# A change to a kernel

A Trainium2 kernel in raw Bass. Each change is traced through the code before it is run; then its result is given, and at the end why.

## The inputs

From the reference program:

~~~python
kernel_name = 'mk_cond_seq_d2_seqx_r4_04b5e0'
~~~

The reference program's inputs, by name, type and shape:

~~~text
x: float32 [2, 1024, 256]
cond_1024: float32 [2, 256]
mask_BxS_bk1: bool [2, 1024]
L0_cond_qkv_w: float32 [768, 256]
L0_cond_qkv_b: float32 [768]
L0_cond_proj_w: float32 [256, 256]
L0_cond_proj_b: float32 [256]
L0_cond_fc1_w: float32 [1024, 256]
L0_cond_fc1_b: float32 [1024]
L0_cond_fc2_w: float32 [256, 1024]
L0_cond_fc2_b: float32 [256]
L0_cond_ada_w: float32 [1536, 256]
L0_cond_ada_b: float32 [1536]
L1_cond_ln_g: float32 [256]
L1_cond_ln_b: float32 [256]
L1_cond_Wg: float32 [256, 256]
L1_cond_bg: float32 [256]
L1_cond_Wb: float32 [256, 256]
L1_cond_bb: float32 [256]
L1_cond_Wqkv: float32 [768, 256]
L1_cond_bqkv: float32 [768]
L1_cond_Wp: float32 [256, 256]
L1_cond_bp: float32 [256]
L1_cond_W1: float32 [1024, 256]
L1_cond_b1: float32 [1024]
L1_cond_W2: float32 [256, 1024]
L1_cond_b2: float32 [256]
~~~

## The kernel

This version passes the check below. Parts that the changes do not touch are left out, as marked.

~~~python
from contextlib import ExitStack
import concourse.bass as bass
from concourse import mybir
ALU = mybir.AluOpType
ACT = mybir.ActivationFunctionType
AX = mybir.AxisListType
F32 = mybir.dt.float32
BF16 = mybir.dt.bfloat16
U8 = mybir.dt.uint8
P = 128
B, N, C = 2, 1024, 256
H, HD = 16, 16
MLP = 4 * C
TT = N // P
CC = C // P
HG = 4
GROUPS = H // HG
QW = 512
QH = N // QW
TQ = QW // P
KT = N // P
ITEMS = GROUPS * QH
FC = MLP // P
TB = 4
BW = N // TB
LAYERS = 2
UNITS = LAYERS * B
EPS = (1e-6, 1e-5)
MASKED = -float(2 ** 30)
PARTS_Q = (0, 0, 0, 1, 1, 2)
PARTS_K = (0, 1, 2, 0, 1, 0)
ROW_MASK = len(PARTS_Q) * HD
ROW_MAX = ROW_MASK + 1
ROWS = ROW_MAX + 3
VW = HD + 1
CW = 32
SLOTS = 3
COLS = dict(qk0=0, qk1=4, fc1=8, mod=16, lng=28, lnb=30)
NCOLS = 32
ROWV = ("v0", "v1", "proj0", "proj1", "fc2", "gate_msa", "gate_mlp", "gamma", "beta", "ln_g", "ln_b")
def schedule():
    plan = [("mod",)] + [("rows", b, k) for b in range(B) for k in range(4)]
    def norm(u, k):
        plan.append(("stats", u, k))
        for th in range(2):
            plan.append(("xn", u, k, th))
            plan.extend(("lnT", u, k, th, cc) for cc in range(CC))
    def scores_max(u, i, s):
        plan.extend(("smax", u, i, 4 * s + k) for k in range(4))
        if s == 7:
            plan.append(("neg", u, i))
            plan.append(("mrow", u, i))
    for u in range(UNITS):
        layer = u // B
        norm(u, 0)
        plan.extend(("qk", u, j) for j in (0, 1, 4, 5, 2, 3, 6, 7))
        plan.append(("bias_in", u, 0))
        plan.extend(("v", u, t) for t in range(TT))
        for i in range(2):
            for s in range(8):
                scores_max(u, i, s)
        for i in range(ITEMS):
            for s in range(8):
                plan.append(("st", u, i, s, 0))
                plan.append(("st", u, i, s, 1))
                if i + 2 < ITEMS:
                    plan.append(("smax", u, i + 2, 4 * s))
                plan.append(("st", u, i, s, 2))
                plan.append(("st", u, i, s, 3))
                if i + 2 < ITEMS:
                    plan.append(("smax", u, i + 2, 4 * s + 1))
                if s > 0:
                    plan.append(("pv", u, i, s - 1))
                elif i > 0:
                    plan.append(("pv", u, i - 1, 7))
                    plan.append(("evac", u, i - 1))
                if i + 2 < ITEMS:
                    plan.append(("smax", u, i + 2, 4 * s + 2))
                    plan.append(("smax", u, i + 2, 4 * s + 3))
                if s == 1 and i > 0:
                    plan.append(("oT", u, i - 1))
                if s == 7 and i + 2 < ITEMS:
                    plan.append(("neg", u, i + 2))
                if s == 2 and 0 < i and i + 1 < ITEMS:
                    plan.append(("mrow", u, i + 1))
        plan.append(("pv", u, ITEMS - 1, 7))
        plan.append(("evac", u, ITEMS - 1))
        plan.append(("oT", u, ITEMS - 1))
        plan.extend(("opT", u, th, cc) for th in range(2) for cc in range(CC))
        plan.extend(("proj", u, t) for t in range(TT))
        if layer == 0:
            norm(u, 1)
            plan.append(("bias_in", u, 1))
            for tb in range(TB):
                plan.extend(("fc1", u, tb, f) for f in range(FC // 2))
                plan.extend(("fc2", u, tb, t) for t in range(2))
        else:
            plan.append(("stats", u, 1))
            plan.extend(("fin", u, t) for t in range(TT))
    fixed = []
    for e in plan:
        fixed.append(e)
    return fixed
def taker(e):
    kind = e[0]
    if kind in ("mod", "rows", "v", "oT", "proj", "fc2"):
        return "dve"
    if kind == "qk":
        return "dve" if e[1] // B == 0 and e[2] < 4 else "act"
    if kind in ("lnT", "mrow", "opT", "fc1"):
        return "act"
    return None
def build(nc, x, cT, mask, adaT, WgT, WbT, qkvT0, qkvT1, projT0, projT1, fc1T, fc2T, cols, rows, out):
    plan = schedule()
    jobs, taken = {}, {"dve": 0, "act": 0}
# ... lines 116 to 121 left out
    def count(kind, *before):
        n = 0
        for e in plan:
            if e[0] == kind:
                n += 1
                if e == (kind, *before):
                    return n
        raise ValueError((kind, before))
    counts = {}
# ... lines 131 to 133 left out
        counts[e] = seen[e[0]]
    scratch = nc.dram_tensor("qk_parts", (2, 2, 3, C, N), BF16, kind="Internal").ap()
    mask_rows = nc.dram_tensor("mask_rows", (3, 2, N), BF16, kind="Internal").ap()
    with ExitStack() as ctx:
        def sb(name, shape, dt=F32):
            return ctx.enter_context(nc.sbuf_tensor(name, shape, dt))
        def bank(name):
            return ctx.enter_context(nc.psum_tensor(name, [P, 512], F32))
        def sem(name):
            return ctx.enter_context(nc.semaphore(name))
        xs = sb("xs", [P, B * TT, C])
        xn = sb("xn", [P, 4, C])
        stat = sb("stat", [P, TT, 6])
        mv = sb("mv", [P, TT, 2])
        rstd = sb("rstd", [P, 2, TT])
        power = sb("power", [P, TT])
# ... lines 150 to 159 left out
        mrow = sb("mrow", [3 * HG, 2, QW], BF16)
# ... lines 161 to 163 left out
        oT = sb("oT", [P, CC, N])
        tmp = sb("tmp", [P, 2, C])
        ge = sb("ge", [P, FC, BW])
        wqkv = [sb(f"wqkv{i}", [P, CC, 3 * C]) for i in range(LAYERS)]
        wproj = [sb(f"wproj{i}", [P, CC, C]) for i in range(LAYERS)]
        wfc1 = sb("wfc1", [P, CC, MLP])
        wfc2 = sb("wfc2", [P, FC, C])
        col = sb("col", [P, NCOLS])
        row = sb("row", [P, len(ROWV), C])
        gate = sb("gate", [P, B, 4, C])
# ... lines 174 to 191 left out
        A = [bank(f"A{i}") for i in range(3)]
        acc = bank("acc")
        M = [bank(f"M{i}") for i in range(2)]
        J = [bank(f"J{i}") for i in range(2)]
# ... lines 196 to 209 left out
        job_full = sem("job_full")
        job_act = sem("job_act")
        job_dve = sem("job_dve")
# ... lines 213 to 216 left out
        rstd_done = sem("rstd_done")
        xn_done = sem("xn_done")
        biased = sem("biased")
# ... lines 220 to 224 left out
        pv_done = sem("pv_done")
# ... lines 226 to 228 left out
        neg_done = sem("neg_done")
        mpart_done = sem("mpart_done")
        mrow_in = [sem(f"mrow_in{i}") for i in range(2)]
        fin_x = sem("fin_x")
        fin_out = sem("fin_out")
        s_out = [sem(f"s_out{k}") for k in range(4)]
        block = ctx.enter_context(nc.Block())
        def slot(u, g):
            return (u * GROUPS + g) % SLOTS
        def loads(u, g):
            return (u * GROUPS + g) // SLOTS + 1
        def item(u, i):
            return u * ITEMS + i
        def wait_bank(eng, e):
            n = jobs[e][0]
            if n >= 2:
                _, w, c = jobs[order[n - 2]]
                eng.wait_ge(job_out[w], c)
            return J[n % 2]
        def job_ready(eng, e):
            eng.wait_ge(job_full, jobs[e][0] + 1)
            return J[jobs[e][0] % 2]
        def job_taken(eng, e):
            _, w, c = jobs[e]
            eng.wait_ge(job_out[w], c)
        LOADS = 2 * len(PARTS_Q) + 2
        @block.sync
        def _(sp):
# ... lines 257 to 265 left out
            def store_parts(u, j):
                n = counts[("qk", u, j)]
                sp.wait_ge(parts_done, n)
                if u >= 2 and j == 0:
                    for g in range(GROUPS):
                        sp.wait_ge(loaded[slot(u - 2, g)], 16 * LOADS * loads(u - 2, g))
                side, cc, th = j // 4, j // 2 % 2, j % 2
                dst = scratch[u % 2, side, :, cc * P:(cc + 1) * P, th * 512:(th + 1) * 512]
                sp.dma_start(dst.rearrange("r c n -> c r n"), parts[:, (n - 1) % 2, :, :]).then_inc(stored[(n - 1) % 2], 16)
            def load_group(u, g):
                s = slot(u, g)
                jn = counts[("qk", u, 5 if g < 2 else 7)]
                for k in range(2):
                    sp.wait_ge(stored[k], 16 * (jn // 2))
                n = u * GROUPS + g
                if n >= SLOTS:
                    pu, pg = divmod(n - SLOTS, GROUPS)
                    sp.wait_ge(st_full, counts[("st", pu, 2 * pg + 1, 7, 3)])
                    sp.wait_ge(mx_full, counts[("smax", pu, 2 * pg + 1, 31)])
                rows_h = slice(g * HG * HD, (g + 1) * HG * HD)
                for dst, side, which in ((qs[s], 0, PARTS_Q), (ks[s], 1, PARTS_K)):
                    for r, part in enumerate(which):
                        sp.dma_start(dst[r * HD:(r + 1) * HD, :, :],
                                     scratch[u % 2, side, part, rows_h, :].rearrange("(h d) n -> d h n", d=HD)).then_inc(loaded[s], 16)
                kind = u if u < B else 2
                for side, dst in enumerate((qs[s], ks[s])):
                    sp.dma_start(dst[ROW_MASK:ROW_MASK + 1, :, :],
                                 mask_rows[kind:kind + 1, side:side + 1, :].to_broadcast([1, HG, N])).then_inc(loaded[s], 16)
            def put_max(u, i):
                e = ("mrow", u, i)
                job_taken(sp, e)
                s, qh = slot(u, i // 2), i % 2
                k = item(u, i) % 2
                for part in range(3):
                    sp.dma_start(qs[s][ROW_MAX + part:ROW_MAX + part + 1, :, qh * QW:(qh + 1) * QW],
                                 mrow[part * HG:(part + 1) * HG, k, :]).then_inc(mrow_in[k], 16)
            sp.wait_ge(s_mask, 1)
            sp.dma_start(mask_rows, mk).then_inc(s_mrows, 16)
            sp.wait_ge(s_mrows, 16)
            sp.wait_ge(s_ones, SLOTS)
            for e in plan:
                if e[0] == "qk":
                    store_parts(e[1], e[2])
                    if e[2] == 5:
                        load_group(e[1], 0)
                        load_group(e[1], 1)
                    if e[2] == 7:
                        load_group(e[1], 2)
                elif e[0] == "mrow":
                    put_max(e[1], e[2])
                elif e[0] == "fin":
                    _, u, t = e
                    sp.wait_ge(fin_x, counts[e])
                    sp.dma_start(out[u % B, t * P:(t + 1) * P, :], xn[:, t % 4, :]).then_inc(s_out[t % 4], 16)
                elif e[0] == "st" and e[2:] == (2, 0, 0):
                    load_group(e[1], 3)
            for k in range(4):
                sp.wait_ge(s_out[k], 16 * B * TT // 4)
        @block.tensor
        def _(pe):
            def mod():
                pe.wait_ge(s_dve0, 1)
                pe.wait_ge(s_ada, 48)
                bank_ = wait_bank(pe, ("mod",))
                chunks = [(wada, sc, m) for m in (0, 1, 2, 3, 6, 7, 8, 9)] + [(wg, cs, 0), (wg, cs, 1), (wb, cs, 0), (wb, cs, 1)]
                for n, (w, v, m) in enumerate(chunks):
                    for k in range(CC):
                        mm = pe.matmul(bank_[:, n * B:(n + 1) * B], w[:, k, m * P:(m + 1) * P], v[:, k, :],
                                       start=(k == 0), stop=(k == CC - 1))
                mm.then_inc(job_full, 1)
            def rows_(b, n):
                bank_ = wait_bank(pe, ("rows", b, n))
                w, v = ((wada[:, :, 2 * C:3 * C], scB), (wada[:, :, 5 * C:6 * C], scB), (wg, cB), (wb, cB))[n]
                for k in range(CC):
                    mm = pe.matmul(bank_[:, 0:C], v[:, k, b, :], w[:, k, :], start=(k == 0), stop=(k == CC - 1))
                mm.then_inc(job_full, 1)
            def lnT(e):
                _, u, k, th, cc = e
                bank_ = wait_bank(pe, e)
                pe.wait_ge(xn_done, 4 * counts[("xn", u, k, th)])
                for t in range(4):
                    mm = pe.transpose(bank_[:, t * P:(t + 1) * P], xn[:, t, cc * P:(cc + 1) * P], idf[:, :])
                mm.then_inc(job_full, 1)
            def qk(e):
                _, u, j = e
                side, cc, th = j // 4, j // 2 % 2, j % 2
                bank_ = wait_bank(pe, e)
                pe.wait_ge(s_w[f"qkv{u // B}"], 16)
                job_taken(pe, ("lnT", u, 0, th, CC - 1))
                for k in range(CC):
                    mm = pe.matmul(bank_[:, :], wqkv[u // B][:, k, side * C + cc * P:side * C + (cc + 1) * P],
                                   hT[:, k, th * 512:(th + 1) * 512], start=(k == 0), stop=(k == CC - 1))
                mm.then_inc(job_full, 1)
            def v(e):
                _, u, t = e
                bank_ = wait_bank(pe, e)
                for k in range(CC):
                    mm = pe.matmul(bank_[:, 0:C], hT[:, k, t * P:(t + 1) * P], wqkv[u // B][:, k, 2 * C:3 * C],
                                   start=(k == 0), stop=(k == CC - 1))
                mm.then_inc(job_full, 1)
            def smax(e):
                _, u, i, m = e
                n = counts[e]
                h, qt, kh = m // 8, m // 2 % 4, m % 2
                s, q0 = slot(u, i // 2), (i % 2) * QW + qt * P
                if m == 0:
                    pe.wait_ge(loaded[s], 16 * LOADS * loads(u, i // 2))
                if n > 2:
                    pe.wait_ge(mx_out, n - 2)
                pe.matmul(M[(n - 1) % 2][:, :], qs[s][0:ROW_MAX, h, q0:q0 + P], ks[s][0:ROW_MAX, h, kh * 512:(kh + 1) * 512],
                          start=True, stop=True).then_inc(mx_full, 1)
            def mrow_(e):
                bank_ = wait_bank(pe, e)
                k = item(e[1], e[2]) % 2
                pe.wait_ge(mpart_done, item(e[1], e[2]) + 1)
                for t in range(TQ):
                    mm = pe.matmul(bank_[0:3 * HG, t * P:(t + 1) * P],
                                   mpart[:, k, :, :].rearrange("p r (h t) -> p (r h) t", t=TQ)[:, :, t], idb[:, :],
                                   start=True, stop=True)
                mm.then_inc(job_full, 1)
            def st(e):
                _, u, i, s, h = e
                n = counts[e]
                sl, q0 = slot(u, i // 2), (i % 2) * QW
                if s == 0 and h == 0:
                    k = item(u, i)
                    pe.wait_ge(mrow_in[k % 2], 48 * (k // 2 + 1))
                if n > 3:
                    pe.wait_ge(exp_done, n - 3)
                pe.matmul(A[(n - 1) % 3][:, :], ks[sl][0:ROWS, h, s * P:(s + 1) * P], qs[sl][0:ROWS, h, q0:q0 + QW],
                          start=True, stop=True).then_inc(st_full, 1)
            def pv(e):
                _, u, i, s = e
                n = counts[e]
                pe.wait_ge(exp_done, HG * n)
                if s == 0:
                    if item(u, i) > 0:
                        pe.wait_ge(acc_out, item(u, i))
                    else:
                        pe.wait_ge(s_acc, 1)
                    if i == 0:
                        job_taken(pe, ("v", u, TT - 1))
                for h in range(HG):
                    mm = pe.matmul(acc[h * CW:h * CW + VW, :], va[:, s, (i // 2) * HG + h, :], prob[:, (n - 1) % 2, h, :],
                                   start=(s == 0), stop=(s == KT - 1), skip_group_check=True)
                mm.then_inc(pv_done, 1)
            def oT_(e):
                bank_ = wait_bank(pe, e)
                n = item(e[1], e[2])
                pe.wait_ge(acc_out, n + 1)
                for t in range(TQ):
                    mm = pe.transpose(bank_[:, t * P:(t + 1) * P], oraw[:, n % 2, t * P:(t + 1) * P], idf[:, :])
                mm.then_inc(job_full, 1)
            def opT(e):
                _, u, th, cc = e
                bank_ = wait_bank(pe, e)
                job_taken(pe, ("oT", u, ITEMS - 1))
                for t in range(4):
                    mm = pe.transpose(bank_[:, t * P:(t + 1) * P], otok[:, 4 * th + t, cc * P:(cc + 1) * P], idf[:, :])
                mm.then_inc(job_full, 1)
            def proj(e):
                _, u, t = e
                bank_ = wait_bank(pe, e)
                pe.wait_ge(s_w[f"proj{u // B}"], 16)
                job_taken(pe, ("opT", u, t // 4, CC - 1))
                for k in range(CC):
                    mm = pe.matmul(bank_[:, 0:C], oT[:, k, t * P:(t + 1) * P], wproj[u // B][:, k, :],
                                   start=(k == 0), stop=(k == CC - 1))
                mm.then_inc(job_full, 1)
            def fc1(e):
                _, u, tb, f2 = e
                bank_ = wait_bank(pe, e)
                pe.wait_ge(s_w["fc1"], 16)
                job_taken(pe, ("lnT", u, 1, tb // 2, CC - 1))
                for f in range(2):
                    for k in range(CC):
                        c0 = (2 * f2 + f) * P
                        mm = pe.matmul(bank_[:, f * BW:(f + 1) * BW], wfc1[:, k, c0:c0 + P], hT[:, k, tb * BW:(tb + 1) * BW],
                                       start=(k == 0), stop=(k == CC - 1))
                mm.then_inc(job_full, 1)
            def fc2(e):
                _, u, tb, t = e
                bank_ = wait_bank(pe, e)
                pe.wait_ge(s_w["fc2"], 16)
                job_taken(pe, ("fc1", u, tb, FC // 2 - 1))
                for f in range(FC):
                    mm = pe.matmul(bank_[:, 0:C], ge[:, f, t * P:(t + 1) * P], wfc2[:, f, :], start=(f == 0), stop=(f == FC - 1))
                mm.then_inc(job_full, 1)
            pe.wait_ge(s_id, 2)
            does = dict(lnT=lnT, qk=qk, v=v, smax=smax, mrow=mrow_, st=st, pv=pv, oT=oT_, opT=opT, proj=proj, fc1=fc1, fc2=fc2)
# ... lines 456 to 463 left out
        def _(act):
# ... lines 465 to 471 left out
            def lnT(e):
                _, u, k, th, cc = e
                if u == 0 and k == 0:
                    act.wait_ge(s_modc, 1)
                if u < B:
                    a, b_ = modc[:, 4 * k + 2 + cc, u % B:u % B + 1], modc[:, 4 * k + cc, u % B:u % B + 1]
                else:
                    a, b_ = l1c[:, cc, u % B:u % B + 1], l1c[:, 2 + cc, u % B:u % B + 1]
                bank_ = job_ready(act, e)
                act.activation(hT[:, cc, th * 512:(th + 1) * 512], bank_[:, :], ACT.Identity, bias=b_, scale=a).then_inc(job_act, 1)
            def qk(e):
                _, u, j = e
                n = counts[e]
                side, cc = j // 4, j // 2 % 2
                c0 = COLS[f"qk{u // B}"] + 2 * side + cc
                bank_ = job_ready(act, e)
                if n > 2:
                    act.wait_ge(parts_done, n - 2)
                act.activation(qf[:, (n - 1) % 2, :], bank_[:, :], ACT.Identity, bias=col[:, c0:c0 + 1]).then_inc(job_act, 1)
            def mrow_(e):
                k = item(e[1], e[2])
                bank_ = job_ready(act, e)
                if k >= 2:
                    act.wait_ge(mrow_in[k % 2], 48 * (k // 2))
                act.activation(mrow[:, k % 2, :], bank_[0:3 * HG, :], ACT.Identity).then_inc(job_act, 1)
            def st(e):
                _, u, i, s, h = e
                n = counts[e]
                step = (n - 1) // HG
                act.wait_ge(st_full, n)
                if step >= 2:
                    act.wait_ge(pv_done, step - 1)
                act.activation(prob[:, step % 2, h, :], A[(n - 1) % 3][:, :], ACT.Exp).then_inc(exp_done, 1)
            def evac(e):
                n = item(e[1], e[2])
                act.wait_ge(pv_done, KT * (n + 1))
                if n >= 2:
                    job_taken(act, ("oT", *divmod(n - 2, ITEMS)))
                act.activation(oraw[:, n % 2, :], acc[:, :], ACT.Identity).then_inc(acc_out, 1)
            def opT(e):
                _, u, th, cc = e
                bank_ = job_ready(act, e)
                act.activation(oT[:, cc, th * 512:(th + 1) * 512], bank_[:, :], ACT.Identity).then_inc(job_act, 1)
            def fc1(e):
                _, u, tb, f2 = e
                bank_ = job_ready(act, e)
                if u == 0 and tb == 0 and f2 == 0:
                    act.wait_ge(s_rows, 1)
                if tb > 0:
                    act.wait_ge(job_full, jobs[("fc2", u, tb - 1, 1)][0] + 1)
                c0 = COLS["fc1"] + 2 * f2
                act.activation(ge[:, 2 * f2, :], bank_[:, 0:BW], ACT.Gelu_apprx_tanh, bias=col[:, c0:c0 + 1])
                act.activation(ge[:, 2 * f2 + 1, :], bank_[:, BW:2 * BW], ACT.Gelu_apprx_tanh, bias=col[:, c0 + 1:c0 + 2]).then_inc(job_act, 1)
            does = dict(lnT=lnT, mrow=mrow_, st=st, evac=evac, opT=opT, fc1=fc1)
            for e in plan:
                if e[0] in does:
                    does[e[0]](e)
# ... lines 529 to 531 left out
        def _(dve):
            own = [0]
            def link(ins):
                own[0] += 1
                ins.then_inc(dve_self, 1)
                dve.wait_ge(dve_self, own[0])
            R = {n: row[:, k, :] for k, n in enumerate(ROWV)}
# ... lines 539 to 550 left out
            def mod():
                bank_ = job_ready(dve, ("mod",))
                bias = col[:, COLS["mod"]:COLS["mod"] + 12].rearrange("p (n o) -> p n o", o=1).to_broadcast([P, 12, B])
                own[0] += 0
                dve.tensor_tensor(modc[:, :, :], bank_[:, 0:12 * B].rearrange("p (n b) -> p n b", b=B), bias, ALU.add).then_inc(job_dve, 1)
                dve.wait_ge(job_dve, jobs[("mod",)][2])
                link(dve.tensor_scalar(modc[:, 2:4, :], modc[:, 2:4, :], 1.0, None, ALU.add))
                link(dve.tensor_scalar(modc[:, 6:8, :], modc[:, 6:8, :], 1.0, None, ALU.add))
                for cc in range(CC):
                    g, b_ = (col[:, COLS[n] + cc:COLS[n] + cc + 1] for n in ("lng", "lnb"))
                    dve.tensor_scalar(l1c[:, cc, :], modc[:, 8 + cc, :], g, None, ALU.mult)
                    link(dve.tensor_scalar(l1c[:, 2 + cc, :], modc[:, 8 + cc, :], b_, None, ALU.mult))
                dve.tensor_tensor(l1c[:, 2:4, :], l1c[:, 2:4, :], modc[:, 10:12, :], ALU.add).then_inc(s_modc, 1)
            def rows_(b, n):
                e = ("rows", b, n)
                bank_ = job_ready(dve, e)
                name = ("gate_msa", "gate_mlp", "gamma", "beta")[n]
                dve.tensor_tensor(gate[:, b, n, :], bank_[:, 0:C], R[name], ALU.add).then_inc(job_dve, 1)
                dve.wait_ge(job_dve, jobs[e][2])
                if n < 2:
                    link(dve.tensor_tensor(gbias[:, b, n, :], gate[:, b, n, :], R[("proj0", "fc2")[n]], ALU.mult))
                if n == 3:
                    link(dve.tensor_tensor(tmp[:, 0, :], gate[:, b, 2, :], R["ln_b"], ALU.mult))
                    link(dve.tensor_tensor(gate[:, b, 3, :], gate[:, b, 3, :], tmp[:, 0, :], ALU.add))
                    i = dve.tensor_tensor(gate[:, b, 2, :], gate[:, b, 2, :], R["ln_g"], ALU.mult)
                    link(i)
                    if b == B - 1:
                        dve.memset(rec[:, :, :, :], 0.0).then_inc(s_rows, 1)
            def stats(e):
                _, u, k = e
                b = u % B
                if k == 0 and u < B:
                    dve.wait_ge(s_x[b], 16)
                if k == 1 or u >= B:
                    pass
                for t in range(TT):
                    i = dve.bn_stats(stat[:, t, :], xs[:, b * TT + t, :])
                link(i)
                for t in range(TT):
                    i = dve.bn_aggr(mv[:, t, :], stat[:, t, :])
                i.then_inc(stats_done, 1)
                dve.wait_ge(stats_done, counts[e])
            def xn_(e):
                _, u, k, th = e
                dve.wait_ge(rstd_done, counts[("stats", u, k)])
                n = counts[e]
                if th == 1:
                    dve.wait_ge(job_full, jobs[("lnT", u, k, 0, CC - 1)][0] + 1)
                elif n > 2:
                    prev = [p for p in plan[:plan.index(e)] if p[0] == "lnT"][-1]
                    dve.wait_ge(job_full, jobs[prev][0] + 1)
                if th == 0 and (before := sum(p[0] == "fin" for p in plan[:plan.index(e)])):
                    for k4 in range(4):
                        dve.wait_ge(s_out[k4], 16 * before // 4)
                for t in range(4):
                    tt = 4 * th + t
                    dve.tensor_scalar(xn[:, t, :], xs[:, (u % B) * TT + tt, :], mv[:, tt, 0:1], rstd[:, 1, tt:tt + 1],
                                      ALU.subtract, ALU.mult).then_inc(xn_done, 1)
            def qk(e):
                _, u, j = e
                n = counts[e]
                cc, th = j // 2 % 2, j % 2
                c0 = COLS["qk0"] + cc
                bank_ = job_ready(dve, e)
                if n > 2:
                    dve.wait_ge(parts_done, n - 2)
                dve.scalar_tensor_tensor(out=qf[:, (n - 1) % 2, :], in0=bank_[:, :], scalar=col[:, c0:c0 + 1],
                                         in1=vq[:, u, th * 512:(th + 1) * 512], op0=ALU.add, op1=ALU.mult).then_inc(job_dve, 1)
            def v(e):
                _, u, t = e
                bank_ = job_ready(dve, e)
                if u > 0 and t == 0:
                    dve.wait_ge(pv_done, counts[("pv", u - 1, ITEMS - 1, KT - 1)])
                dve.tensor_tensor(va[:, t, :, 0:HD], bank_[:, 0:C].rearrange("p (h d) -> p h d", h=H),
                                  R[f"v{u // B}"].rearrange("p (h d) -> p h d", h=H), ALU.add).then_inc(job_dve, 1)
            def smax(e):
                _, u, i, m = e
                n = counts[e]
                dve.wait_ge(mx_full, n)
                dve.tensor_reduce(mx[:, item(u, i) % 2, m // 2, m % 2:m % 2 + 1], M[(n - 1) % 2][:, :], AX.X, ALU.max).then_inc(mx_out, 1)
            def neg(e):
                k = item(e[1], e[2])
                dve.wait_ge(mx_out, counts[("smax", e[1], e[2], 31)])
                if k >= 2:
                    dve.wait_ge(mpart_done, k - 1)
                dve.tensor_reduce(negm[:, k % 2, :], mx[:, k % 2, :, :], AX.X, ALU.max, negate=True).then_inc(neg_done, 1)
                dve.wait_ge(neg_done, k + 1)
            def oT_(e):
# ... lines 639 to 645 left out
                    link(dve.tensor_scalar(r, r, float(C) ** -0.5, None, ALU.mult))
                g, qh = i // 2, i % 2
                if i < 2 and u > 0:
                    dve.wait_ge(job_full, jobs[("opT", u - 1, 1, CC - 1)][0] + 1)
                dst = otok[:, qh * TQ:(qh + 1) * TQ, g * HG * HD:(g + 1) * HG * HD].rearrange("p t (h d) -> p t h d", h=HG)
                dve.tensor_tensor(dst, o[:, :, :, 0:HD], r.rearrange("p t (h o) -> p t h o", o=1).to_broadcast([P, TQ, HG, HD]),
                                  ALU.mult).then_inc(job_dve, 1)
            def residual(e, t, k):
                u = e[1]
                bank_ = job_ready(dve, e)
                xt = xs[:, (u % B) * TT + t, :]
                if k == 0 or t == 0:
                    dve.wait_ge(biased, counts[("bias_in", u, k)])
                if u < B:
                    link(dve.tensor_tensor(tmp[:, t % 2, :], bank_[:, 0:C], gate[:, u % B, k, :], ALU.mult))
                    dve.tensor_tensor(xt, tmp[:, t % 2, :], xt, ALU.add).then_inc(job_dve, 1)
                else:
                    dve.tensor_tensor(xt, bank_[:, 0:C], xt, ALU.add).then_inc(job_dve, 1)
                if t == TT - 1:
                    dve.wait_ge(job_dve, jobs[e][2])
            def fin(e):
                _, u, t = e
                b = u % B
                k = t % 4
                n = counts[e]
                if t == 0:
                    dve.wait_ge(rstd_done, counts[("stats", u, 1)])
                if n > 4:
                    dve.wait_ge(s_out[k], 16 * ((n - 1) // 4))
                    dve.wait_ge(fin_x, n - 4)
                link(dve.tensor_scalar(xn[:, k, :], xs[:, b * TT + t, :], mv[:, t, 0:1], rstd[:, 1, t:t + 1], ALU.subtract, ALU.mult))
                link(dve.tensor_tensor(xn[:, k, :], xn[:, k, :], gate[:, b, 2, :], ALU.mult))
                link(dve.tensor_tensor(xn[:, k, :], xn[:, k, :], gate[:, b, 3, :], ALU.add))
                dve.tensor_tensor(xn[:, k, :], xn[:, k, :], xs[:, b * TT + t, :], ALU.add).then_inc(fin_x, 1)
            does = dict(stats=stats, xn=xn_, v=v, smax=smax, neg=neg, oT=oT_, fin=fin)
            for e in plan:
                if e[0] == "mod":
                    mod()
# ... lines 684 to 694 left out
        def _(pool):
            own = [0]
            def link(ins):
                own[0] += 1
                ins.then_inc(pool_self, 1)
                pool.wait_ge(pool_self, own[0])
# ... lines 701 to 706 left out
            for s in range(SLOTS):
                pool.memset(ks[s][ROW_MASK:ROWS, :, :], 1.0).then_inc(s_ones, 1)
                pool.wait_ge(s_ones, s + 1)
            pool.memset(power[:, :], -0.5).then_inc(s_const, 1)
            link(pool.memset(va[:, :, :, HD:VW], 1.0))
            def stats(e):
                _, u, k = e
                pool.wait_ge(stats_done, counts[e])
                pool.wait_ge(s_const, 1)
                if counts[e] > 1:
                    prev = [p for p in plan[:plan.index(e)] if p[0] in ("xn", "fin")][-1]
                    if prev[0] == "xn":
                        pool.wait_ge(xn_done, 4 * counts[prev])
                    else:
                        pool.wait_ge(fin_x, counts[prev])
                link(pool.tensor_scalar(rstd[:, 0, :], mv[:, :, 1], EPS[u // B], 1.0, ALU.add, ALU.mult))
                pool.tensor_tensor(rstd[:, 1, :], rstd[:, 0, :], power[:, :], ALU.pow).then_inc(rstd_done, 1)
            def qk(e):
                n = counts[e]
                k = (n - 1) % 2
                job_taken(pool, e)
                if n > 2:
                    pool.wait_ge(stored[k], 16 * ((n - 1) // 2))
                f = qf[:, k, :]
                link(pool.tensor_scalar(parts[:, k, 0, :], f, 1.0, 0.0, ALU.mult, ALU.add))
                link(pool.tensor_tensor(f, f, parts[:, k, 0, :], ALU.subtract))
                link(pool.tensor_scalar(parts[:, k, 1, :], f, 1.0, 0.0, ALU.mult, ALU.add))
                pool.tensor_tensor(parts[:, k, 2, :], f, parts[:, k, 1, :], ALU.subtract).then_inc(parts_done, 1)
            def neg(e):
                n = item(e[1], e[2])
                k = n % 2
                pool.wait_ge(neg_done, n + 1)
                if n >= 2:
                    pool.wait_ge(job_full, jobs[("mrow", *divmod(n - 2, ITEMS))][0] + 1)
                f = negm[:, k, :]
                link(pool.tensor_scalar(mpart[:, k, 0, :], f, 1.0, 0.0, ALU.mult, ALU.add))
                link(pool.tensor_tensor(f, f, mpart[:, k, 0, :], ALU.subtract))
                link(pool.tensor_scalar(mpart[:, k, 1, :], f, 1.0, 0.0, ALU.mult, ALU.add))
                pool.tensor_tensor(mpart[:, k, 2, :], f, mpart[:, k, 1, :], ALU.subtract).then_inc(mpart_done, 1)
            def bias_in(e):
                _, u, k = e
                pool.wait_ge(xn_done, 4 * counts[("xn", u, k, 1)])
                if u == 0 and k == 0:
                    pool.wait_ge(s_rows, 1)
                bias = gbias[:, u % B, k, :] if u < B else row[:, ROWV.index("proj1"), :]
                for t in range(TT):
                    xt = xs[:, (u % B) * TT + t, :]
                    i = pool.tensor_tensor(xt, xt, bias, ALU.add)
                i.then_inc(biased, 1)
            does = dict(stats=stats, qk=qk, neg=neg, bias_in=bias_in)
            for e in plan:
                if e[0] in does:
                    does[e[0]](e)
def kernel(**inputs):
# ... lines 761 to 764 left out
    def t(w):
        return np.ascontiguousarray(w.T)
    def chunks(v):
        return v.reshape(-1, P).T
# ... lines 769 to 775 left out
    rows = np.stack([b0[2 * C:], b1[2 * C:], a["L0_cond_proj_b"], a["L1_cond_bp"], a["L0_cond_fc2_b"], ada[2], ada[5],
                     a["L1_cond_bg"], a["L1_cond_bb"], a["L1_cond_ln_g"], a["L1_cond_ln_b"]])
# ... lines 778 to 785 left out
    args = [nc.dram_tensor(n, v.shape, mybir.dt.from_np(v.dtype), kind="ExternalInput").ap() for n, v in arrays.items()]
    args.append(nc.dram_tensor("out_0", (B, N, C), F32, kind="ExternalOutput").ap())
# ... lines 788 to 791 left out
~~~

## The check

Each version is built for the chip and then run in the instruction-level simulator with its race detector on. The run must end, and the outputs must be finite and agree with the reference within bounds. A version can fail by a data race, a semaphore race, a deadlock, NaN or inf, wrong values, a read of memory that it has not written, or a refusal by the build. The simulator fills memory that was never written with NaN and refuses most reads of bytes that still belong to an earlier tile. The race detector takes semaphore waits and drains, with what follows from them, as order. Queue order serves between TensorE's matmuls and transposes, except in the row-tile case below; on another engine it does not order a compute instruction's write after an earlier compute instruction's read, whatever the distance. It also counts as data races, when nothing orders them, two engines on one PSUM bank and 32-partition quadrant, reads included; two matmuls from different row tiles of one tiling mode into one bank and quadrant; and two Pool instructions in which different Q7 cores both read or both write the same 16 partitions, the cores being counted from each operand's start partition. A wait on an engine's compute instruction covers its earlier compute instructions. Most reads of SBUF or PSUM bytes last written under another tensor's name are refused, padding included.

## Change 1, to the kernel above

~~~diff
--- before.py
+++ after.py
@@ -1,3 +1,4 @@
+import math
 from contextlib import ExitStack
 import concourse.bass as bass
 from concourse import mybir
@@ -26,6 +27,8 @@
 LAYERS = 2
 UNITS = LAYERS * B
 EPS = (1e-6, 1e-5)
+GELU_SCALE = (2.0 / math.pi) ** 0.5
+GELU_CUBE = 0.044715
 MASKED = -float(2 ** 30)
 PARTS_Q = (0, 0, 0, 1, 1, 2)
 PARTS_K = (0, 1, 2, 0, 1, 0)
@@ -39,68 +42,94 @@
 NCOLS = 32
 ROWV = ("v0", "v1", "proj0", "proj1", "fc2", "gate_msa", "gate_mlp", "gamma", "beta", "ln_g", "ln_b")
 def schedule():
-    plan = [("mod",)] + [("rows", b, k) for b in range(B) for k in range(4)]
+    plan = []
     def norm(u, k):
-        plan.append(("stats", u, k))
-        for th in range(2):
-            plan.append(("xn", u, k, th))
-            plan.extend(("lnT", u, k, th, cc) for cc in range(CC))
-    def scores_max(u, i, s):
-        plan.extend(("smax", u, i, 4 * s + k) for k in range(4))
+        return [[("stats", u, k, 0)], [("stats", u, k, 1)],
+                *[[("xn", u, k, th)] + [("lnT", u, k, th, cc) for cc in range(CC)] for th in range(2)]]
+    def before(u):
+        steps = [*norm(u, 0), *[[("qk", u, j), ("qk", u, j + 1)] for j in (0, 4, 2, 6)]]
+        steps[-1].append(("bias_in", u, 0))
+        return steps
+    def after(u):
+        def half(th):
+            return [[("opT", u, th, cc) for cc in range(CC)], [("proj", u, t) for t in range(4 * th, 4 * th + 4)]]
+        if u >= B:
+            return [*half(0), [("stats", u, 1, 0)], *half(1), [("stats", u, 1, 1)], *[[("fin", u, t)] for t in range(TT)]]
+        n = norm(u, 1)
+        steps = [*half(0), n[0], *half(1), *n[1:]]
+        steps[-1].append(("bias_in", u, 1))
+        for tb in range(TB):
+            f = [[("fc1", u, tb, k)] for k in range(4)]
+            g = [[("tanh", u, tb, k)] for k in range(4)]
+            o = [[("gelu", u, tb, k)] for k in range(4)]
+            steps += [f[0] + f[1], g[0] + g[1], o[0] + o[1] + f[2] + f[3], g[2] + g[3], o[2] + o[3],
+                      [("fc2", u, tb, 0), ("fc2", u, tb, 1)]]
+        return steps
+    def scores_max(u, i, m):
+        u, i = u + i // ITEMS, i % ITEMS
+        return [("smax", u, i, m)] if u < UNITS else []
+    def after_max(kind, u, i):
+        u, i = u + i // ITEMS, i % ITEMS
+        return [(kind, u, i)] if u < UNITS else []
+    plan += [("mod",)] + [("rows", b, k) for b in range(B) for k in range(4)]
+    for steps in before(0):
+        plan += steps
+    plan += [("load", 0, 0), ("load", 0, 1), ("load", 0, 2)]
+    side = [[("v", 0, t)] for t in range(TT)] + before(1)
+    for s in range(16):
+        for k in range(4):
+            plan += scores_max(0, s // 8, 4 * (s % 8) + k)
+            if k % 2:
+                plan += side.pop(0) if side else []
         if s == 7:
-            plan.append(("neg", u, i))
-            plan.append(("mrow", u, i))
+            plan += [("neg", 0, 0)]
+        if s == 10:
+            plan += [("mrow", 0, 0)]
+    plan += [("neg", 0, 1)]
+    for steps in side:
+        plan += steps
     for u in range(UNITS):
-        layer = u // B
-        norm(u, 0)
-        plan.extend(("qk", u, j) for j in (0, 1, 4, 5, 2, 3, 6, 7))
-        plan.append(("bias_in", u, 0))
-        plan.extend(("v", u, t) for t in range(TT))
-        for i in range(2):
-            for s in range(8):
-                scores_max(u, i, s)
+        side = [[]] + (after(u - 1) if u > 0 else []) + (before(u + 1) if 0 < u < UNITS - 1 else [])
         for i in range(ITEMS):
-            for s in range(8):
-                plan.append(("st", u, i, s, 0))
-                plan.append(("st", u, i, s, 1))
-                if i + 2 < ITEMS:
-                    plan.append(("smax", u, i + 2, 4 * s))
-                plan.append(("st", u, i, s, 2))
-                plan.append(("st", u, i, s, 3))
-                if i + 2 < ITEMS:
-                    plan.append(("smax", u, i + 2, 4 * s + 1))
+            for s in range(KT):
+                plan += [("st", u, i, s, 0), ("st", u, i, s, 1)]
+                plan += scores_max(u, i + 2, 4 * s)
+                plan += [("st", u, i, s, 2), ("st", u, i, s, 3)]
+                plan += scores_max(u, i + 2, 4 * s + 1)
                 if s > 0:
                     plan.append(("pv", u, i, s - 1))
                 elif i > 0:
-                    plan.append(("pv", u, i - 1, 7))
-                    plan.append(("evac", u, i - 1))
-                if i + 2 < ITEMS:
-                    plan.append(("smax", u, i + 2, 4 * s + 2))
-                    plan.append(("smax", u, i + 2, 4 * s + 3))
-                if s == 1 and i > 0:
-                    plan.append(("oT", u, i - 1))
-                if s == 7 and i + 2 < ITEMS:
-                    plan.append(("neg", u, i + 2))
-                if s == 2 and 0 < i and i + 1 < ITEMS:
-                    plan.append(("mrow", u, i + 1))
-        plan.append(("pv", u, ITEMS - 1, 7))
-        plan.append(("evac", u, ITEMS - 1))
-        plan.append(("oT", u, ITEMS - 1))
-        plan.extend(("opT", u, th, cc) for th in range(2) for cc in range(CC))
-        plan.extend(("proj", u, t) for t in range(TT))
-        if layer == 0:
-            norm(u, 1)
-            plan.append(("bias_in", u, 1))
-            for tb in range(TB):
-                plan.extend(("fc1", u, tb, f) for f in range(FC // 2))
-                plan.extend(("fc2", u, tb, t) for t in range(2))
-        else:
-            plan.append(("stats", u, 1))
-            plan.extend(("fin", u, t) for t in range(TT))
-    fixed = []
-    for e in plan:
-        fixed.append(e)
-    return fixed
+                    plan += [("pv", u, i - 1, KT - 1), ("evac", u, i - 1)]
+                elif u > 0:
+                    plan += [("pv", u - 1, ITEMS - 1, KT - 1), ("evac", u - 1, ITEMS - 1)]
+                plan += scores_max(u, i + 2, 4 * s + 2)
+                if u > 0 and i == 0 and s == 0:
+                    plan.append(("v", u, KT - 1))
+                if i == ITEMS - 1 and s > 0 and u + 1 < UNITS:
+                    plan.append(("v", u + 1, s - 1))
+                if side:
+                    plan += side.pop(0)
+                plan += scores_max(u, i + 2, 4 * s + 3)
+                if s == 1 and u * ITEMS + i > 0:
+                    plan.append(("oT", *divmod(u * ITEMS + i - 1, ITEMS)))
+                if s == 2:
+                    plan += after_max("mrow", u, i + 1)
+                if s == 7:
+                    plan += after_max("neg", u, i + 2)
+                if (i, s) == (0, 1) and u > 0:
+                    plan.append(("load", u, 2))
+                if (i, s) == (2, 1):
+                    plan.append(("load", u, 3))
+                if (i, s) == (5, 3) and u + 1 < UNITS:
+                    plan.append(("load", u + 1, 0))
+                if (i, s) == (6, 1) and u + 1 < UNITS:
+                    plan.append(("load", u + 1, 1))
+        assert not side
+    u = UNITS - 1
+    plan += [("pv", u, ITEMS - 1, KT - 1), ("evac", u, ITEMS - 1), ("oT", u, ITEMS - 1)]
+    for steps in after(u):
+        plan += steps
+    return plan
 def taker(e):
     kind = e[0]
     if kind in ("mod", "rows", "v", "oT", "proj", "fc2"):
@@ -164,6 +193,7 @@
         oT = sb("oT", [P, CC, N])
         tmp = sb("tmp", [P, 2, C])
         ge = sb("ge", [P, FC, BW])
+        gi = sb("gi", [P, 2, 2, BW])
         wqkv = [sb(f"wqkv{i}", [P, CC, 3 * C]) for i in range(LAYERS)]
         wproj = [sb(f"wproj{i}", [P, CC, C]) for i in range(LAYERS)]
         wfc1 = sb("wfc1", [P, CC, MLP])
@@ -229,6 +259,9 @@
         neg_done = sem("neg_done")
         mpart_done = sem("mpart_done")
         mrow_in = [sem(f"mrow_in{i}") for i in range(2)]
+        cube_done = sem("cube_done")
+        tanh_done = sem("tanh_done")
+        gelu_done = sem("gelu_done")
         fin_x = sem("fin_x")
         fin_out = sem("fin_out")
         s_out = [sem(f"s_out{k}") for k in range(4)]
@@ -306,19 +339,14 @@
             for e in plan:
                 if e[0] == "qk":
                     store_parts(e[1], e[2])
-                    if e[2] == 5:
-                        load_group(e[1], 0)
-                        load_group(e[1], 1)
-                    if e[2] == 7:
-                        load_group(e[1], 2)
                 elif e[0] == "mrow":
                     put_max(e[1], e[2])
                 elif e[0] == "fin":
                     _, u, t = e
                     sp.wait_ge(fin_x, counts[e])
                     sp.dma_start(out[u % B, t * P:(t + 1) * P, :], xn[:, t % 4, :]).then_inc(s_out[t % 4], 16)
-                elif e[0] == "st" and e[2:] == (2, 0, 0):
-                    load_group(e[1], 3)
+                elif e[0] == "load":
+                    load_group(e[1], e[2])
             for k in range(4):
                 sp.wait_ge(s_out[k], 16 * B * TT // 4)
         @block.tensor
@@ -398,13 +426,13 @@
                 _, u, i, s = e
                 n = counts[e]
                 pe.wait_ge(exp_done, HG * n)
+                if i == 0:
+                    job_taken(pe, ("v", u, s))
                 if s == 0:
                     if item(u, i) > 0:
                         pe.wait_ge(acc_out, item(u, i))
                     else:
                         pe.wait_ge(s_acc, 1)
-                    if i == 0:
-                        job_taken(pe, ("v", u, TT - 1))
                 for h in range(HG):
                     mm = pe.matmul(acc[h * CW:h * CW + VW, :], va[:, s, (i // 2) * HG + h, :], prob[:, (n - 1) % 2, h, :],
                                    start=(s == 0), stop=(s == KT - 1), skip_group_check=True)
@@ -419,7 +447,7 @@
             def opT(e):
                 _, u, th, cc = e
                 bank_ = wait_bank(pe, e)
-                job_taken(pe, ("oT", u, ITEMS - 1))
+                job_taken(pe, ("oT", u, ITEMS - 2 + th))
                 for t in range(4):
                     mm = pe.transpose(bank_[:, t * P:(t + 1) * P], otok[:, 4 * th + t, cc * P:(cc + 1) * P], idf[:, :])
                 mm.then_inc(job_full, 1)
@@ -447,7 +475,7 @@
                 _, u, tb, t = e
                 bank_ = wait_bank(pe, e)
                 pe.wait_ge(s_w["fc2"], 16)
-                job_taken(pe, ("fc1", u, tb, FC // 2 - 1))
+                pe.wait_ge(gelu_done, counts[("gelu", u, tb, FC // 2 - 1)])
                 for f in range(FC):
                     mm = pe.matmul(bank_[:, 0:C], ge[:, f, t * P:(t + 1) * P], wfc2[:, f, :], start=(f == 0), stop=(f == FC - 1))
                 mm.then_inc(job_full, 1)
@@ -519,10 +547,20 @@
                     act.wait_ge(s_rows, 1)
                 if tb > 0:
                     act.wait_ge(job_full, jobs[("fc2", u, tb - 1, 1)][0] + 1)
-                c0 = COLS["fc1"] + 2 * f2
-                act.activation(ge[:, 2 * f2, :], bank_[:, 0:BW], ACT.Gelu_apprx_tanh, bias=col[:, c0:c0 + 1])
-                act.activation(ge[:, 2 * f2 + 1, :], bank_[:, BW:2 * BW], ACT.Gelu_apprx_tanh, bias=col[:, c0 + 1:c0 + 2]).then_inc(job_act, 1)
-            does = dict(lnT=lnT, mrow=mrow_, st=st, evac=evac, opT=opT, fc1=fc1)
+                n = counts[e]
+                if n > 2:
+                    act.wait_ge(gelu_done, n - 2)
+                for k in range(2):
+                    b_ = col[:, COLS["fc1"] + 2 * f2 + k:COLS["fc1"] + 2 * f2 + k + 1]
+                    act.activation(gi[:, (n - 1) % 2, k, :], bank_[:, k * BW:(k + 1) * BW], ACT.Square, bias=b_)
+                    i = act.activation(ge[:, 2 * f2 + k, :], bank_[:, k * BW:(k + 1) * BW], ACT.Identity, bias=b_)
+                i.then_inc(job_act, 1)
+            def tanh(e):
+                n = counts[e]
+                g = gi[:, (n - 1) % 2, :, :]
+                act.wait_ge(cube_done, n)
+                act.activation(g, g, ACT.Tanh, scale=GELU_SCALE).then_inc(tanh_done, 1)
+            does = dict(lnT=lnT, mrow=mrow_, st=st, evac=evac, opT=opT, fc1=fc1, tanh=tanh)
             for e in plan:
                 if e[0] in does:
                     does[e[0]](e)
@@ -569,6 +607,8 @@
                 dve.wait_ge(job_dve, jobs[e][2])
                 if n < 2:
                     link(dve.tensor_tensor(gbias[:, b, n, :], gate[:, b, n, :], R[("proj0", "fc2")[n]], ALU.mult))
+                if n == 1:
+                    link(dve.tensor_scalar(gate[:, b, n, :], gate[:, b, n, :], 0.5, None, ALU.mult))
                 if n == 3:
                     link(dve.tensor_tensor(tmp[:, 0, :], gate[:, b, 2, :], R["ln_b"], ALU.mult))
                     link(dve.tensor_tensor(gate[:, b, 3, :], gate[:, b, 3, :], tmp[:, 0, :], ALU.add))
@@ -577,26 +617,22 @@
                     if b == B - 1:
                         dve.memset(rec[:, :, :, :], 0.0).then_inc(s_rows, 1)
             def stats(e):
-                _, u, k = e
+                _, u, k, th = e
                 b = u % B
                 if k == 0 and u < B:
                     dve.wait_ge(s_x[b], 16)
-                if k == 1 or u >= B:
-                    pass
-                for t in range(TT):
+                for t in range(4 * th, 4 * th + 4):
                     i = dve.bn_stats(stat[:, t, :], xs[:, b * TT + t, :])
                 link(i)
-                for t in range(TT):
+                for t in range(4 * th, 4 * th + 4):
                     i = dve.bn_aggr(mv[:, t, :], stat[:, t, :])
                 i.then_inc(stats_done, 1)
                 dve.wait_ge(stats_done, counts[e])
             def xn_(e):
                 _, u, k, th = e
-                dve.wait_ge(rstd_done, counts[("stats", u, k)])
-                n = counts[e]
-                if th == 1:
-                    dve.wait_ge(job_full, jobs[("lnT", u, k, 0, CC - 1)][0] + 1)
-                elif n > 2:
+                dve.wait_ge(rstd_done, counts[("stats", u, k, th)])
+                n = counts[e]
+                if n > 1:
                     prev = [p for p in plan[:plan.index(e)] if p[0] == "lnT"][-1]
                     dve.wait_ge(job_full, jobs[prev][0] + 1)
                 if th == 0 and (before := sum(p[0] == "fin" for p in plan[:plan.index(e)])):
@@ -619,8 +655,8 @@
             def v(e):
                 _, u, t = e
                 bank_ = job_ready(dve, e)
-                if u > 0 and t == 0:
-                    dve.wait_ge(pv_done, counts[("pv", u - 1, ITEMS - 1, KT - 1)])
+                if u > 0:
+                    dve.wait_ge(pv_done, counts[("pv", u - 1, ITEMS - 1, t)])
                 dve.tensor_tensor(va[:, t, :, 0:HD], bank_[:, 0:C].rearrange("p (h d) -> p h d", h=H),
                                   R[f"v{u // B}"].rearrange("p (h d) -> p h d", h=H), ALU.add).then_inc(job_dve, 1)
             def smax(e):
@@ -646,7 +682,7 @@
                     link(dve.tensor_scalar(r, r, float(C) ** -0.5, None, ALU.mult))
                 g, qh = i // 2, i % 2
                 if i < 2 and u > 0:
-                    dve.wait_ge(job_full, jobs[("opT", u - 1, 1, CC - 1)][0] + 1)
+                    dve.wait_ge(job_full, jobs[("opT", u - 1, i, CC - 1)][0] + 1)
                 dst = otok[:, qh * TQ:(qh + 1) * TQ, g * HG * HD:(g + 1) * HG * HD].rearrange("p t (h d) -> p t h d", h=HG)
                 dve.tensor_tensor(dst, o[:, :, :, 0:HD], r.rearrange("p t (h o) -> p t h o", o=1).to_broadcast([P, TQ, HG, HD]),
                                   ALU.mult).then_inc(job_dve, 1)
@@ -663,13 +699,20 @@
                     dve.tensor_tensor(xt, bank_[:, 0:C], xt, ALU.add).then_inc(job_dve, 1)
                 if t == TT - 1:
                     dve.wait_ge(job_dve, jobs[e][2])
+            def gelu(e):
+                _, u, tb, f2 = e
+                n = counts[e]
+                dve.wait_ge(tanh_done, n)
+                y = ge[:, 2 * f2:2 * f2 + 2, :]
+                dve.scalar_tensor_tensor(out=y, in0=gi[:, (n - 1) % 2, :, :], scalar=1.0, in1=y, op0=ALU.add,
+                                         op1=ALU.mult).then_inc(gelu_done, 1)
             def fin(e):
                 _, u, t = e
                 b = u % B
                 k = t % 4
                 n = counts[e]
                 if t == 0:
-                    dve.wait_ge(rstd_done, counts[("stats", u, 1)])
+                    dve.wait_ge(rstd_done, counts[("stats", u, 1, 1)])
                 if n > 4:
                     dve.wait_ge(s_out[k], 16 * ((n - 1) // 4))
                     dve.wait_ge(fin_x, n - 4)
@@ -677,7 +720,7 @@
                 link(dve.tensor_tensor(xn[:, k, :], xn[:, k, :], gate[:, b, 2, :], ALU.mult))
                 link(dve.tensor_tensor(xn[:, k, :], xn[:, k, :], gate[:, b, 3, :], ALU.add))
                 dve.tensor_tensor(xn[:, k, :], xn[:, k, :], xs[:, b * TT + t, :], ALU.add).then_inc(fin_x, 1)
-            does = dict(stats=stats, xn=xn_, v=v, smax=smax, neg=neg, oT=oT_, fin=fin)
+            does = dict(stats=stats, xn=xn_, v=v, smax=smax, neg=neg, oT=oT_, fin=fin, gelu=gelu)
             for e in plan:
                 if e[0] == "mod":
                     mod()
@@ -710,17 +753,17 @@
             pool.memset(power[:, :], -0.5).then_inc(s_const, 1)
             link(pool.memset(va[:, :, :, HD:VW], 1.0))
             def stats(e):
-                _, u, k = e
+                _, u, k, th = e
+                ts = slice(4 * th, 4 * th + 4)
                 pool.wait_ge(stats_done, counts[e])
                 pool.wait_ge(s_const, 1)
-                if counts[e] > 1:
-                    prev = [p for p in plan[:plan.index(e)] if p[0] in ("xn", "fin")][-1]
-                    if prev[0] == "xn":
-                        pool.wait_ge(xn_done, 4 * counts[prev])
-                    else:
-                        pool.wait_ge(fin_x, counts[prev])
-                link(pool.tensor_scalar(rstd[:, 0, :], mv[:, :, 1], EPS[u // B], 1.0, ALU.add, ALU.mult))
-                pool.tensor_tensor(rstd[:, 1, :], rstd[:, 0, :], power[:, :], ALU.pow).then_inc(rstd_done, 1)
+                readers = [p for p in plan[:plan.index(e)] if p[0] == "fin" or p[0] == "xn" and p[3] == th]
+                if readers and readers[-1][0] == "xn":
+                    pool.wait_ge(xn_done, 4 * counts[readers[-1]])
+                elif readers:
+                    pool.wait_ge(fin_x, counts[readers[-1]])
+                link(pool.tensor_scalar(rstd[:, 0, ts], mv[:, ts, 1], EPS[u // B], 1.0, ALU.add, ALU.mult))
+                pool.tensor_tensor(rstd[:, 1, ts], rstd[:, 0, ts], power[:, ts], ALU.pow).then_inc(rstd_done, 1)
             def qk(e):
                 n = counts[e]
                 k = (n - 1) % 2
@@ -753,7 +796,14 @@
                     xt = xs[:, (u % B) * TT + t, :]
                     i = pool.tensor_tensor(xt, xt, bias, ALU.add)
                 i.then_inc(biased, 1)
-            does = dict(stats=stats, qk=qk, neg=neg, bias_in=bias_in)
+            def fc1(e):
+                _, u, tb, f2 = e
+                n = counts[e]
+                g = gi[:, (n - 1) % 2, :, :]
+                job_taken(pool, e)
+                link(pool.tensor_scalar(g, g, GELU_CUBE, 1.0, ALU.mult, ALU.add))
+                pool.tensor_tensor(g, g, ge[:, 2 * f2:2 * f2 + 2, :], ALU.mult).then_inc(cube_done, 1)
+            does = dict(stats=stats, qk=qk, neg=neg, bias_in=bias_in, fc1=fc1)
             for e in plan:
                 if e[0] in does:
                     does[e[0]](e)
~~~

### Trace

1. Hunks in order.
- Constants: `GELU_SCALE`, `GELU_CUBE`.
- `schedule()`: the previous unit's tail and the next unit's norm/qk become side steps inside attention. `stats` splits into halves; `tanh`, `gelu`, `load` are new events.
- `gi` [P,2,2,256] F32, 4 KiB per partition. Semaphores `cube_done`, `tanh_done`, `gelu_done`.
- SP: loads follow `load` events.
- PE: `pv` waits v tile by tile; `opT` waits on `oT` item 6+th; `fc2` waits `gelu_done`.
- ACT: `fc1` writes Square to `gi` and Identity to `ge`; new `tanh`.
- DVE: gate_mlp is halved; `stats`, `xn`, `v`, `oT`, `fin` waits change; new `gelu`.
- Pool: `stats` by half; new `fc1`.

2. Plan, loop part. For u=1, side is [] + after(0) + before(2). after(0) has 8+24=32 steps and before(2) has 4+4=8, so 41 of 64 places are used and `assert not side` holds. At i=0: s=1 opT half 0, s=2 proj 0..3, s=3 stats(0,1,0), s=4 opT half 1, s=5 proj 4..7, s=6 stats(0,1,1), s=7 xn. For u=3, after(2) has 14 steps. after(3) is appended after the loop with nothing between its steps.

3. Loads: can SP block for ever? `load(1,2)` is n=6 and needs slot user (0,3), whose st and smax are earlier in the plan. `load(u,3)` at (2,1) needs (u,0), items 0 and 1, done. `load(u+1,0)` at (5,3) needs (u,1), items 2 and 3, done; for u=1 and 2 the qk stores for u+1 fall at i=4, s=5 to i=5, s=0, and unit 1's come before the loop. `load(u+1,1)` at (6,1) needs (u,2), items 4 and 5, done. smax(u+1,0) starts at i=6, after its load. Unit 2's stores wait on unit 0's loads, all earlier. No cycle here.

4. v and hT. `pe.wait` in pv is `job_taken(pe, ("v", u, s))`. v(u+1,s-1) comes after pv(u,7,s-1) at i=7, and v(u,7) after pv(u-1,7,7) at i=0, s=0. DVE's `pv_done` wait for tile t is thus on an earlier event. hT is next rewritten by lnT at i=0, s=7; ACT's `job_ready` follows PE's earlier v matmuls, and matmuls complete in program order. Closed.

5. otok. oT(u-1,6) writes qh=0 and item 7 writes qh=1, matching 4*th+t in opT. Rewriting by oT(u,i) for i<2 waits for opT(u-1,i), placed at s=1 and s=4 of item 0, before oT(u,0) at i=1, s=1. The left-out part of `oT_` is not needed for this.

6. GELU chain. FC//2 is 4 fc1 events per tb. fc1 n=1 writes gi[0]; n=3 reuses it after `gelu_done` 1. Pool takes the job, links the scale, then multiplies by `ge` and raises `cube_done`; ACT waits it, then `tanh_done`; DVE waits that and writes `ge` in place. Each write follows the other engines' accesses through these waits. The unsignalled Square and first Identity are earlier on ACT than the signalled one, so the job_act wait covers them. `ge` at u=1, tb=0 against fc2(0,3,1): fc1's `job_full` lies behind that matmul on PE. Value: x(1+0.044715x²), tanh, then (1+t)x, with 0.5 in gate_mlp; `gbias` is formed before the halving and is linked, so it keeps its full weight. The arithmetic holds. All operands are SBUF at partition 0 for Pool, and PSUM is read only by ACT.

7. mv, stat, rstd halves. bn_aggr writes mv after `link(i)`, which waits out earlier xn reads. Pool's rewrite of rstd waits for the last xn of that half or fin. fin t=0 waits on stats th=1, covering th=0 by Pool order and both signals. Closed.

8. xs across the split: does stats(u,1,0) see proj 3's result? `residual` ends with `dve.tensor_tensor(xt, ..., xt, ALU.add).then_inc(job_dve, 1)` and waits only `if t == TT - 1`. So after t=3 there is no wait. Formerly stats came only after proj 7, where that wait stood.
 In the loop (u-1=0,1,2): after proj 3 at s=2, DVE runs smax 11, 12, 13, 14 and then stats. smax 14 waits `mx_full`, which PE raised after `mx_out` for smax 12; smax 12 is later on DVE than proj 3, and a wait on an engine's compute instruction covers its earlier compute instructions. So these three trips are ordered.

9. Same question for u=3, after the loop: steps run opT, opT, proj 0..3, then stats(3,1,0). No smax, neg or oT lies between. In stats, `if k == 0 and u < B` is false for (3,1), so no wait is issued there; the loop is `for t in range(4 * th, 4 * th + 4)` with bn_stats reading xs[:, 8+t, :] (b=1). For u>=B residual has no link either. What covers the tiles: proj 3's `job_ready` follows PE's `wait_bank` on the job two back, proj 1, so tiles 0 and 1 are complete. Tiles 2 and 3 have no wait behind them: `job_dve` for them is waited only by PE, for proj 4 and 5, which DVE has not waited on yet. `link(i)` comes after all four bn_stats, too late.

10. Does DVE's own order close it? The Trainium skill's VectorE page states that the drain between DVE instructions does not make a same-engine read after write safe: a semaphore is needed, and a measured tail of a just-written tile was stale. bn_stats t=0 and t=1 lie between proj 3 and its reader, and the page says one intervening op removed staleness in that measurement; the check, though, counts waits and drains as order, not distance. The code elsewhere links such dependences. The DVE dispatch lines 684 to 694 are left out and are unchanged; nothing printed puts a wait there.

11. Remaining places, briefly. mrow, neg and put_max use global items; neg(n) waits mrow(n-2), earlier in the plan. `load` carries no job. bias_in(u,1) waits for xn th=1, and fc2's first residual waits `biased`. The full space total cannot be formed from the printed lines.

12. Weighing: no deadlock or wrong formula appears. The one open access is the last unit's stats(3,1,0), reading xs tiles 2 and 3 just written by proj 2 and 3 on DVE with no wait. It occurs on every schedule, so a data race is forecast.

Verdict before the run: it fails with a data race (chance of passing: 9 in 100).

### Result

The version failed with a data race.

~~~text
RaceCondition: Single-core race (core 0)
READ(xs) without proper synchronization with prior op WRITE(xs) which is DVE instruction #1515, but this READ is only synchronized with DVE instructions through #1514.
Prior Instruction I-14332 : DVE TensorTensor wait:S[biased]>=6 out=[dt.float32@xs_set+2560:[[4096, 128], [1, 256]]] in=[dt.float32@J1_set:[[512, 128], [1, 256]], dt.float32@xs_set+2560:[[4096, 128], [1, 256]]] op=AluOpType.add  update:S[job_dve]++1
Current Instruction I-14338 : DVE BNStats out=[dt.float32@stat_set+12:[[48, 128], [1, 6]]] in=[dt.float32@xs_set+2560:[[4096, 128], [1, 256]]] 
~~~

## Trying a fix

Step 9 found it: `xs_set+2560` is tile 10, so #1515 is proj 2's add, and `stat_set+12` is the t=2 `bn_stats`; the wait reaches only #1514, proj 1. The split `stats` needs `residual` to wait after each half's last tile.

~~~diff
--- before.py
+++ after.py
@@ -698,5 +698,5 @@
                 else:
                     dve.tensor_tensor(xt, bank_[:, 0:C], xt, ALU.add).then_inc(job_dve, 1)
-                if t == TT - 1:
+                if t % 4 == 3:
                     dve.wait_ge(job_dve, jobs[e][2])
             def gelu(e):
~~~

After proj 3, DVE waits for that add's own `job_dve` count, which covers tiles 0 to 3 before `bn_stats`; t=7 keeps its wait for the second half. The awaited instruction is already issued, so no cycle arises, and no count or space total changes. fc2 at t=3 gains a harmless wait. What remains unproved is the short tail of proj 4 to 7, stats and `fin`, and the final values, which the race may have hidden. Chance of passing: 88 in 100.

The patched version passed the check.

The pass confirms that the wait after proj 3 closes the reported access and that no later part of the check objects; the patched version was not run on a chip. The patch cures the fault and keeps the split of `stats`. It gives up a little DVE freedom after proj 3 of units 0 to 2, which step 8 found already ordered. That "fc2 at t=3 gains a harmless wait" is likely, since it rests on the left-out dispatch lines.

## Why change 1 failed

The rule, from the check, the message and the Trainium skill's VectorE page, is that a DVE read after a DVE write needs a semaphore wait or an explicit drain. Before change 1 `stats` followed proj 7, whose own wait covered every tile. The page also measured that one intervening op removes staleness, and here other DVE ops intervene, so harm on a chip is not settled.

The trace in hindsight. Step 9 decided it, with the right unit, tiles and missing wait.

Step 9 is false in "waited only by PE, for proj 4 and 5": the next jobs after proj 3 are opT(3,1,0) and opT(3,1,1), and their `wait_bank` takes proj 2 and proj 3.

Step 10 is incomplete in "bn_stats t=0 and t=1 lie between proj 3 and its reader": proj 3's reader is bn_stats t=3, so t=0, 1 and 2 lie between; for proj 2 they are proj 3 and bn_stats t=0 and 1.

The first result settles tile 2; tile 3 follows from the code but is not named. The patched version's one wait covers both.

To carry over. When a reduction over a buffer is split and moved ahead of the last producer, check that some wait, the producer's own or one behind another engine's, covers the producer's last write at the new boundary. Check the final unit too, where the interleaved work that gave order by chance is gone.
